# A change to a kernel

A Trainium2 kernel in Tile for eight cores. Each change is traced through the code before it is run; then its result is given, and at the end why.

## The inputs

From the reference program:

~~~python
kernel_name = 'mk_adaln_ffn_d1_seqx_r4_e15d12'
~~~

The reference program's inputs, by name, type and shape, before any split over the cores:

~~~text
x: bfloat16 [64, 64, 1024]
cond_128: bfloat16 [64, 128]
L0_cond_W0: bfloat16 [128, 128]
L0_cond_b0: bfloat16 [128]
L0_cond_W1: bfloat16 [128, 128]
L0_cond_b1: bfloat16 [128]
L0_cond_W2: bfloat16 [128, 8]
L0_cond_b2: bfloat16 [8]
L0_cond_weight: bfloat16 [8, 64, 64, 1]
L0_cond_bias_k: bfloat16 [8, 64]
L0_ffn_W: bfloat16 [1024, 1024]
L0_ffn_b: bfloat16 [1024]
L0_ffn_A: bfloat16 [64, 1024]
L0_ffn_B: bfloat16 [1024, 64]
L0_ffn_gate_w: bfloat16 [4, 1024]
L0_ffn_gate_b: bfloat16 [4]
~~~

## The kernel

This version passes the check below.

~~~python
from concourse import mybir, masks
import concourse.bass as bass
from concourse.libnrt import CoreAddress, logical_to_physical_core_id, get_dma_mask_from_physical
BF = mybir.dt.bfloat16
F32 = mybir.dt.float32
ACTF = mybir.ActivationFunctionType
ALU = mybir.AluOpType
AX = mybir.AxisListType
E = mybir.EngineType
CORES = ("core_a", "core_b", "hbm")
LOWEST = -3.0e38
SPAN = [(64, 65), (65, 67), (67, 71), (71, 72)]
def input_shard_spec():
    return {"x": (CORES, None, None), "cond_128": (CORES, None), "L0_ffn_W": ("hbm", None)}
def kernel(tc, ins, outs):
    nc = tc.nc
    out = outs[0][:, :, :].rearrange("(r g b) i f -> r g (b i) f", r=8, g=4)
    x = ins["x"][:, :, :].rearrange("(g b) i f -> g (b i) f", g=4)
    W = ins["L0_ffn_W"][:, :].rearrange("(r p) d -> p r d", p=128)
    row = lambda n: ins[n][:].rearrange("(o k) -> o k", o=1)
    col = lambda n: ins[n][:].rearrange("(p o) -> p o", o=1)
    steps = [(g, h0, 256) for g0 in (0, 2) for j in (0, 256) for g in (g0, g0 + 1) for h0 in (j, j + 512)]
    NST = len(steps)
    with (
        tc.sbuf_pool(name="const", bufs=1) as const,
        tc.sbuf_pool(name="small", bufs=2) as small,
        tc.psum_pool(name="psm", bufs=1) as psm,
        tc.psum_pool(name="ptp", bufs=3) as ptp,
        tc.psum_pool(name="py", bufs=2) as py,
        tc.psum_pool(name="po", bufs=2) as po,
        tc.manual_schedule(),
    ):
        T = lambda shape, name, dt=BF: const.tile(shape, dt, name=name)
        condT, w0, w1, w2 = T([128, 8], "condT"), T([128, 128], "w0"), T([128, 128], "w1"), T([128, 8], "w2")
        b0, b1, b2 = T([128, 1], "b0"), T([128, 1], "b1"), T([1, 8], "b2")
        wk, bk = T([128, 4, 64], "wk"), T([128, 4], "bk")
        xs = [T([128, 1024], f"xs{g}") for g in range(4)]
        wnr = [T([128, 1024], f"wn{r}") for r in range(4)]
        agn, gb4, gb = T([68, 1024], "agn"), T([1, 4], "gb4"), T([128, 72], "gb")
        bn, BT = T([128, 8, 64], "bn"), T([65, 1024], "BT")
        rcv = [T([128, 8, steps[s][2]], f"rcv{s}") for s in range(NST)]
        osb = [T([128, steps[s][2]], f"osb{s}") for s in range(NST)]
        ident, ones = T([128, 128], "ident"), T([128, 512], "ones")
        D, Gbd = T([128, 16], "D"), [T([128, 128], f"Gbd{g}") for g in range(4)]
        S, w2x, b2x = T([68, 8], "S"), T([128, 8, 16], "w2x"), T([1, 8, 16], "b2x")
        ones16, ones128 = T([128, 128], "ones16"), T([128, 128], "ones128")
        zT = [T([65, 128], f"zT{g}") for g in range(4)]
        cm = [T([128, 9], f"cm{g}", F32) for g in range(4)]
        floor, dummy = T([128, 8], "floor", F32), T([128, 1], "dummy", F32)
        agT = T([128, 8, 72], "agT")
        WT = [T([128, 2, 2, 8, 128], f"WT{j}") for j in range(2)]
        yT = [T([128, 8, 128], f"yT{g}") for g in range(4)]
        gbc = T([128, 4, 128], "gbc")
        halves = {nc.scalar: nc.scalar.partition_id() % 2}
        nc.sync.dma_start(out=condT[:], in_=ins["cond_128"][:, :].rearrange("b d -> d b"))
        nc.sync.dma_start(out=w0[:], in_=ins["L0_cond_W0"][:, :])
        nc.gpsimd.dma_start(out=b1[:], in_=col("L0_cond_b1"))
        nc.sync.dma_start(out=b0[:], in_=col("L0_cond_b0"))
        nc.sync.dma_start(out=w1[:], in_=ins["L0_cond_W1"][:, :])
        nc.sync.dma_start(out=w2[:], in_=ins["L0_cond_W2"][:, :])
        nc.sync.dma_start(out=b2[:], in_=row("L0_cond_b2"))
        nc.vector.memset(ones[:, 0:128], 1.0)
        nc.vector.memset(ones[:, 128:512], 1.0)
        nc.sync.dma_start(out=wk[:], in_=ins["L0_cond_weight"][:, :, :, :].rearrange("k (o c) i u -> (k o) c (i u)", c=4))
        masks.make_identity(nc, ident[:])
        nc.gpsimd.dma_start(out=agn[64:68, :], in_=ins["L0_ffn_gate_w"][:, :])
        nc.gpsimd.dma_start(out=wnr[0][:], in_=W[:, 0])
        nc.gpsimd.dma_start(out=wnr[1][:], in_=W[:, 1])
        cc_ctx = tc.collective(replica_groups=[list(range(8))], shared_outs=[r[:] for r in rcv] + [w[:] for w in WT], sems=NST + 4)
        cc = cc_ctx.__enter__()
        nc.sync.dma_start(out=gb4[:], in_=row("L0_ffn_gate_b"))
        nc.sync.dma_start(out=bk[:], in_=ins["L0_cond_bias_k"][:, :].rearrange("k (o c) -> (k o) c", c=4))
        nc.sync.dma_start(out=xs[0][:], in_=x[0])
        nc.sync.dma_start(out=agn[0:64, :], in_=ins["L0_ffn_A"][:, :])
        nc.sync.dma_start(out=BT[64:65, :], in_=row("L0_ffn_b"))
        nc.sync.dma_start(out=wnr[2][:], in_=W[:, 2])
        nc.sync.dma_start(out=bn[:], in_=ins["L0_ffn_B"][:, :].rearrange("(p q) j -> p q j", p=128))
        nc.scalar.activation(dummy[:], ones[:, 0:1], ACTF.Gelu)
        nc.vector.memset(ones16[:], 1.0 / 16)
        nc.vector.memset(ones128[:], 1.0 / 128)
        for g in range(4):
            nc.vector.memset(Gbd[g][:], 0.0)
        nc.vector.memset(gb[:], 0.0)
        nc.vector.memset(floor[:], LOWEST)
        for g in range(4):
            nc.vector.memset(zT[g][64:65, :], 1.0)
            nc.vector.memset(cm[g][:], LOWEST)
        halves[nc.vector] = nc.vector.partition_id() % 2
        with nc.allow_low_precision("0/1 entries"):
            nc.vector.tensor_reduce(D[:], ident[:].rearrange("p (m o) -> p o m", m=8), axis=AX.X, op=ALU.add)
        for k, (a, b) in enumerate(SPAN):
            nc.vector.tensor_copy(S[:, a - 64:b - 64], ident[0:68, 64 + k:65 + k].to_broadcast([68, b - a]))
        warm = po.tile([128, 512], F32, name="op")
        def keep_warm(n, times=1):
            for _ in range(times):
                nc.tensor.matmul(warm[:, 0:n], ones[:, 0:128], ones[:, 0:n], start=True, stop=True)
        V, A = nc.vector.tensor_copy, nc.scalar.copy
        def w_turn(rc):
            src = wnr[rc]
            tp = ptp.tile([128, 8, 128], BF, name="tp")
            for c in range(8):
                nc.tensor.transpose(tp[:, c, :], src[:, c * 128:(c + 1) * 128], ident[:])
            return tp
        def w_block(rc, eng):
            tp = w_turn(rc)
            w_out(rc, tp, eng)
        def w_out(rc, tp, eng):
            half = halves[nc.vector if eng == V else nc.scalar]
            eng(WT[rc // 2][:, rc % 2, bass.ds(half, 1)], tp[:].unsqueeze(1))
        def ag_block(eng):
            tp = ptp.tile([128, 8, 128], BF, name="tp")
            for c in range(8):
                nc.tensor.transpose(tp[:, c, 0:64], agn[0:64, c * 128:(c + 1) * 128], ident[0:64, 0:64])
            eng(agT[:, :, 0:64], tp[:, :, 0:64])
            gt = po.tile([128, 512], F32, name="op")
            for c in range(8):
                nc.tensor.matmul(gt[:, 8 * c:8 * c + 8], agn[:, c * 128:(c + 1) * 128], S[:], start=True, stop=True)
            nc.scalar.copy(agT[:, :, 64:72], gt[:, 0:64].rearrange("p (c n) -> p c n", c=8))
        def b_block(eng):
            tp = ptp.tile([128, 8, 128], BF, name="tp")
            for c in range(8):
                nc.tensor.transpose(tp[0:64, c, :], bn[:, c, :], ident[:])
            eng(BT[0:64, :].rearrange("j (p c) -> j c p", c=8), tp[0:64])
        keep_warm(128, 2)
        keep_warm(512, 4)
        keep_warm(128, 2)
        m1 = psm.tile([128, 512], F32, name="sm")
        nc.tensor.matmul(m1[:, 0:8], w0[:], condT[:], start=True, stop=True)
        keep_warm(128, 6)
        h1 = small.tile([128, 8], BF, name="h1")
        nc.scalar.activation(h1[:], m1[:, 0:8], ACTF.Gelu, bias=b0[:])
        m2 = py.tile([128, 512], F32, name="yp")
        nc.tensor.matmul(m2[:, 0:8], w1[:], h1[:], start=True, stop=True)
        h2 = small.tile([128, 8], BF, name="h2")
        nc.scalar.activation(h2[:], m2[:, 0:8], ACTF.Gelu, bias=b1[:])
        nc.scalar.activation(dummy[:], h2[:, 0:1], ACTF.Exp, scale=0.0)
        nc.vector.tensor_copy(w2x[:], w2[:].unsqueeze(2).to_broadcast([128, 8, 16]))
        nc.vector.tensor_copy(b2x[:], b2[:].unsqueeze(2).to_broadcast([1, 8, 16]))
        L = psm.tile([128, 512], F32, name="sm")
        Ls = py.tile([128, 512], F32, name="yp")
        keep_warm(128, 5)
        nc.tensor.matmul(L[:, 0:64].rearrange("p (b k) -> p b k", b=8), ones[0:1, 0:128], b2[:].unsqueeze(1).to_broadcast([1, 8, 8]), start=True, stop=False)
        for b in range(8):
            nc.tensor.matmul(L[:, 8 * b:8 * b + 8], h2[:, b:b + 1].to_broadcast([128, 128]), w2[:], start=False, stop=(b == 7))
        nc.tensor.matmul(Ls[:, 0:8], w2x[:].rearrange("p k n -> p (k n)"), h2[:], start=True, stop=False)
        nc.tensor.matmul(Ls[:, 0:8], b2x[:].rearrange("o k n -> o (k n)"), ones[0:1, 0:8], start=False, stop=True)
        mx = small.tile([128, 8], F32, name="mx")
        nc.vector.tensor_reduce(mx[:], L[:, 0:64].rearrange("p (b k) -> p b k", b=8), axis=AX.X, op=ALU.max)
        tt = small.tile([128, 8], F32, name="tt")
        nc.vector.tensor_sub(tt[:], Ls[:, 0:8], mx[:])
        ex = small.tile([128, 8], BF, name="ex")
        nc.scalar.activation(ex[:], tt[:], ACTF.Exp)
        for k, (a, b) in enumerate(SPAN):
            nc.gpsimd.tensor_copy(gb[0:1, a:b], gb4[:, k:k + 1].to_broadcast([1, b - a]))
        keep_warm(128, 4)
        w0p = w_turn(0)
        keep_warm(128, 2)
        R = small.tile([128, 8, 16], BF, name="R")
        nc.vector.tensor_mul(R[:], ex[:].unsqueeze(2).to_broadcast([128, 8, 16]), D[:].unsqueeze(1).to_broadcast([128, 8, 16]))
        w_out(0, w0p, A)
        sums = py.tile([128, 512], F32, name="yp")
        nc.tensor.matmul(sums[:, 0:8], ones16[:], ex[:], start=True, stop=True)
        rs = small.tile([128, 8], F32, name="rs")
        nc.vector.reciprocal(rs[:], sums[:, 0:8])
        gqt = psm.tile([128, 512], F32, name="sm")
        gq = gqt[:, 0:256].rearrange("p (c q o) -> p c q o", c=4, q=4)
        Rt = R[:].rearrange("p (q t) o -> p t q o", t=2)
        for t in range(2):
            for c in range(4):
                nc.tensor.matmul(gq[64 * t:64 * t + 64, c], wk[:, c, :], Rt[:, t], start=True, stop=True)
        gbt = po.tile([128, 512], F32, name="op")
        gbq = gbt[:].rearrange("p (c b o) -> p c b o", c=4, b=8)
        for c in range(4):
            nc.tensor.matmul(gbq[:, c], bk[:, c:c + 1].to_broadcast([128, 128]), R[:], start=True, stop=True)
        w1p = w_turn(1)
        Gv = lambda q, t: Gbd[q][64 * t:64 * t + 64, 64 * t:64 * t + 64].rearrange("p (o c) -> p c o", c=4)
        rst = rs[:].rearrange("p (q t) -> p t q", t=2)
        gbv = gbc[:].rearrange("p q (t o c) -> p c (q t) o", t=2, c=4)
        def scaled(q, t, eng):
            ps = slice(64 * t, 64 * t + 64)
            if eng is nc.vector:
                nc.vector.tensor_scalar(Gv(q, t), gq[ps, :, q, :], rs[ps, 2 * q + t:2 * q + t + 1], None, ALU.mult)
            else:
                nc.scalar.activation(Gv(q, t), gq[ps, :, q, :], ACTF.Copy, scale=rs[ps, 2 * q + t:2 * q + t + 1])
        scaled(0, 0, nc.vector)
        scaled(0, 1, nc.vector)
        nc.vector.tensor_mul(gbv[:, :, 0:2, :], gbq[:, :, 0:2, :], rs[:, 0:2].unsqueeze(1).unsqueeze(3).to_broadcast([128, 4, 2, 16]))
        def y_half(g, hf, act):
            gv = gbc[:, g, :].unsqueeze(1).to_broadcast([128, 4, 128])
            yp = py.tile([128, 512], F32, name="yp")
            yv = yp[:].rearrange("p (c t) -> p c t", c=4)
            if act:
                nc.tensor.matmul(yv, ones128[:], gv, start=True, stop=False)
            for c in range(4):
                nc.tensor.matmul(yp[:, c * 128:(c + 1) * 128], xs[g][:, (hf * 4 + c) * 128:(hf * 4 + c + 1) * 128], Gbd[g][:], start=not act, stop=not act or c == 3)
            if act:
                nc.scalar.copy(yT[g][:, hf * 4:hf * 4 + 4, :], yv)
            else:
                nc.vector.tensor_add(yT[g][:, hf * 4:hf * 4 + 4, :], yv, gv)
        def y_both(g):
            y_half(g, 0, False)
            y_half(g, 1, False)
        def z_scores(g):
            zp = py.tile([128, 512], F32, name="yp")
            nc.tensor.matmul(zp[:, 0:72], ones[:, 0:128], gb[:], start=True, stop=False)
            for c in range(8):
                nc.tensor.matmul(zp[:, 0:72], yT[g][:, c, :], agT[:, c, :], start=False, stop=(c == 7))
            nc.vector.tensor_tensor_scan(cm[g][:, 1:9], zp[:, 64:72], floor[:], LOWEST, ALU.max, ALU.max)
            zm = small.tile([128, 64], BF, name="zm")
            nc.vector.scalar_tensor_tensor(zm[:].rearrange("p (m j) -> p m j", m=8), cm[g][:, 0:8].unsqueeze(2).to_broadcast([128, 8, 8]), cm[g][:, 8:9],
                                           zp[:, 0:64].rearrange("p (m j) -> p m j", m=8), ALU.is_lt, ALU.mult)
            return zm
        def z_turn(g, zm):
            tp = py.tile([128, 512], F32, name="yp")
            nc.tensor.matmul(tp[0:64, 0:128], zm[:], ident[:], start=True, stop=True)
            nc.vector.tensor_copy(zT[g][0:64, :], tp[0:64, 0:128])
        def o_main(s, c0=0, c1=8, op=None):
            g, h0, n = steps[s]
            op = po.tile([128, 512], F32, name="op") if op is None else op
            for c in range(c0, c1):
                nc.tensor.matmul(op[:, 0:n].rearrange("p (i n) -> p i n", i=2), yT[g][:, c, :], WT[h0 % 512 // 256][:, :, h0 // 512, c, :], start=(c == 0), stop=False)
            return op
        def o_end(s, op, act):
            g, h0, n = steps[s]
            hs = slice(h0, h0 + n)
            if act:
                nc.tensor.matmul(op[:, 0:n], ident[:], xs[g][:, hs], start=False, stop=False)
            nc.tensor.matmul(op[:, 0:n], zT[g][:], BT[:, hs], start=False, stop=True)
            if act:
                nc.scalar.copy(osb[s][:], op[:, 0:n])
            else:
                nc.vector.tensor_add(osb[s][:], op[:, 0:n], xs[g][:, hs])
        for t in range(2):
            scaled(1, t, nc.scalar)
        w_out(1, w1p, V)
        y_half(0, 0, False)
        y_half(0, 1, True)
        ag_block(V)
        nc.vector.tensor_mul(gbv[:, :, 2:8, :], gbq[:, :, 2:8, :], rs[:, 2:8].unsqueeze(1).unsqueeze(3).to_broadcast([128, 4, 6, 16]))
        b_block(A)
        zm = z_scores(0)
        def to_root(arm, s):
            r = arm.logical % 8
            if r != 0:
                tgt = logical_to_physical_core_id(arm.logical - r, arm.node_id_4)
                ca = CoreAddress.from_physical(tgt)
                m = get_dma_mask_from_physical(arm.pa.phys, tgt)
                cc.remote_dma(rcv[s][:, r, :], osb[s][:], remote_sem=cc.sems[s], pid=ca.pnc, routing_id=ca.rid, dma_engine_mask=m)
        def pool_arms(*work):
            for arm in tc.SwitchCoreId([E.Pool], n=128):
                r = arm.logical % 8
                tgt = logical_to_physical_core_id(arm.logical - r + (r ^ 1), arm.node_id_4)
                ca = CoreAddress.from_physical(tgt)
                m = get_dma_mask_from_physical(arm.pa.phys, tgt)
                back = get_dma_mask_from_physical(tgt, arm.pa.phys)
                for kind, k in work:
                    if kind == "send":
                        to_root(arm, k)
                        continue
                    if kind in ("load", "root load"):
                        if (r == 0) == (kind == "root load"):
                            nc.gpsimd.dma_start(out=xs[k][:], in_=x[k])
                        continue
                    half = r % 2 if kind == "give" else 1 - r % 2
                    piece = WT[k // 2][:, k % 2, half]
                    if kind == "give":
                        cc.remote_dma(piece, piece, remote_sem=cc.sems[NST + k], pid=ca.pnc, routing_id=ca.rid, dma_engine_mask=m)
                    else:
                        cc.wait_inc(cc.sems[NST + k], bin(back).count("1"), acquire=[piece])
        def finish(s, g_turn, zm, act=False):
            op = o_main(s, 0, 4)
            z_turn(g_turn, zm)
            o_main(s, 4, 8, op)
            o_end(s, op, act)
        def whole(s, act=False):
            o_end(s, o_main(s), act)
        pool_arms(("give", 0), ("give", 1))
        nc.gpsimd.dma_start(out=xs[1][:], in_=x[1])
        nc.gpsimd.dma_start(out=wnr[3][:], in_=W[:, 3])
        pool_arms(("take", 0), ("take", 1))
        p0 = o_main(0, 0, 5)
        z_turn(0, zm)
        o_main(0, 5, 8, p0)
        o_end(0, p0, False)
        whole(1)
        y_half(1, 0, False)
        y_half(1, 1, True)
        w_block(2, A)
        w_block(3, A)
        for q in range(2, 4):
            for t in range(2):
                scaled(q, t, nc.scalar)
        pool_arms(("root load", 2), ("root load", 3), ("send", 0), ("give", 2), ("send", 1), ("load", 2), ("load", 3), ("give", 3))
        zm = z_scores(1)
        finish(2, 1, zm)
        whole(3)
        pool_arms(("take", 2), ("take", 3))
        whole(4)
        whole(5)
        y_both(2)
        whole(6)
        zm = z_scores(2)
        whole(7)
        finish(8, 2, zm)
        y_both(3)
        whole(9)
        zm = z_scores(3)
        finish(10, 3, zm)
        for i in range(11, NST):
            whole(i)
        for arm in tc.SwitchCoreId([E.Pool, E.SP], n=128):
            r = arm.logical % 8
            if r == 0:
                cc.wait_entry_barrier(synchronizes=[])
                inc = 0
                for q in range(1, 8):
                    pq = logical_to_physical_core_id(arm.logical + q, arm.node_id_4)
                    inc += bin(get_dma_mask_from_physical(pq, arm.pa.phys)).count("1")
                for s in range(NST):
                    cc.wait_inc(cc.sems[s], inc, acquire=[rcv[s][:]])
                for s in range(NST):
                    g, h0, n = steps[s]
                    hs = slice(h0, h0 + n)
                    nc.sync.dma_start(out=out[0, g, :, hs], in_=osb[s][:])
                    nc.sync.dma_start(out=out[1:8, g, :, hs].rearrange("r p f -> p r f"), in_=rcv[s][:, 1:8, :])
            else:
                for s in range(2, NST):
                    to_root(arm, s)
        cc_ctx.__exit__(None, None, None)
~~~

## The check

Each version is built for the chip and then run in the instruction-level simulator with its race detector on. The run must end, and the outputs must be finite and agree with the reference within bounds. A version can fail by a data race, a semaphore race, a deadlock, NaN or inf, wrong values, a read of memory that it has not written, or a refusal by the build. The simulator fills memory that was never written with NaN and refuses most reads of bytes that still belong to an earlier tile. Tile gives a tile its slot at its first write; tiles of one tag take their slots in the order in which the code first writes them, while other ready work may be reordered; a deadlock over slots is found when the kernel is built.

## Change 1, to the kernel above

~~~diff
--- before.py
+++ after.py
@@ -19,7 +19,7 @@
     W = ins["L0_ffn_W"][:, :].rearrange("(r p) d -> p r d", p=128)
     row = lambda n: ins[n][:].rearrange("(o k) -> o k", o=1)
     col = lambda n: ins[n][:].rearrange("(p o) -> p o", o=1)
-    steps = [(g, h0, 256) for g0 in (0, 2) for j in (0, 256) for g in (g0, g0 + 1) for h0 in (j, j + 512)]
+    steps = [(g, h0, 256) for gs, j in (((0, 1, 2), 0), ((0, 1, 2), 256), ((3,), 0), ((3,), 256)) for g in gs for h0 in (j, j + 512)]
     NST = len(steps)
     with (
         tc.sbuf_pool(name="const", bufs=1) as const,
@@ -278,34 +278,34 @@
         nc.gpsimd.dma_start(out=xs[1][:], in_=x[1])
         nc.gpsimd.dma_start(out=wnr[3][:], in_=W[:, 3])
         pool_arms(("take", 0), ("take", 1))
-        p0 = o_main(0, 0, 5)
-        z_turn(0, zm)
-        o_main(0, 5, 8, p0)
-        o_end(0, p0, False)
-        whole(1)
-        y_half(1, 0, False)
-        y_half(1, 1, True)
+        def split(s, at, *between):
+            p = o_main(s, 0, at)
+            for f, *args in between:
+                f(*args)
+            o_main(s, at, 8, p)
+            o_end(s, p, False)
+        split(0, 5, (z_turn, 0, zm))
+        split(1, 4, (y_half, 1, 0, False), (y_half, 1, 1, True))
         w_block(2, A)
+        pool_arms(("root load", 2), ("root load", 3), ("send", 0), ("send", 1), ("load", 2), ("give", 2), ("load", 3))
+        zm = z_scores(1)
+        split(2, 6, (z_turn, 1, zm))
+        for t in range(2):
+            scaled(2, t, nc.scalar)
         w_block(3, A)
-        for q in range(2, 4):
-            for t in range(2):
-                scaled(q, t, nc.scalar)
-        pool_arms(("root load", 2), ("root load", 3), ("send", 0), ("give", 2), ("send", 1), ("load", 2), ("load", 3), ("give", 3))
-        zm = z_scores(1)
-        finish(2, 1, zm)
-        whole(3)
-        pool_arms(("take", 2), ("take", 3))
-        whole(4)
+        split(3, 4, (y_half, 2, 0, False), (y_half, 2, 1, True))
+        zm = z_scores(2)
+        split(4, 6, (z_turn, 2, zm))
+        for t in range(2):
+            scaled(3, t, nc.scalar)
         whole(5)
-        y_both(2)
+        pool_arms(("send", 2), ("give", 3), ("send", 3), ("take", 2), ("take", 3))
         whole(6)
-        zm = z_scores(2)
         whole(7)
-        finish(8, 2, zm)
-        y_both(3)
-        whole(9)
+        whole(8)
+        split(9, 4, (y_half, 3, 0, False), (y_half, 3, 1, False))
         zm = z_scores(3)
-        finish(10, 3, zm)
+        split(10, 6, (z_turn, 3, zm))
         for i in range(11, NST):
             whole(i)
         for arm in tc.SwitchCoreId([E.Pool, E.SP], n=128):
@@ -324,6 +324,6 @@
                     nc.sync.dma_start(out=out[0, g, :, hs], in_=osb[s][:])
                     nc.sync.dma_start(out=out[1:8, g, :, hs].rearrange("r p f -> p r f"), in_=rcv[s][:, 1:8, :])
             else:
-                for s in range(2, NST):
+                for s in range(4, NST):
                     to_root(arm, s)
         cc_ctx.__exit__(None, None, None)
~~~

### Trace

1. Hunks in order.
- `steps`: same tuple form with a new order. It drives `rcv[s]`, `osb[s]`, `cc.sems[s]`, the `WT` index and the output slices.
- Middle hunk: adds `split`, which holds one `op` bank open across other work (`po`, with `py` inside). `y_half` and `z_turn` for groups 1 to 3 move.
- `scaled(2)` and `scaled(3)` move later, so `gqt` (`psm`) lives longer.
- `w_block(3, A)` moves after the first mixed `pool_arms`. The give, send, load and take lists are regrouped.
- Last hunk: the tail send range becomes `range(4, NST)`.

2. Is `steps` still a full cover? ((0,1,2),0) gives s0=(0,0), s1=(0,512), s2=(1,0), s3=(1,512), s4=(2,0), s5=(2,512). ((0,1,2),256) gives s6=(0,256), s7=(0,768), s8=(1,256), s9=(1,768), s10=(2,256), s11=(2,768). Then s12=(3,0), s13=(3,512), s14=(3,256), s15=(3,768). That is 16 entries, four groups by four column blocks, each once. `NST` stays 16, so `sems=NST + 4` and the give semaphores 16 to 19 stay. Widths stay 256, so `rcv` and `osb` keep their sizes. The root's output loop unpacks the same tuple.

3. Does each step run once? Splits 0, 1, 2, 3, 4; whole 5, 6, 7, 8; split 9, split 10; whole 11 to 15. All 16 `osb` tiles are written once.

4. Is `yT[g]` written before its reader?
- s0 and s1 use `yT[0]`, from the unchanged earlier `y_half(0, ...)`.
- s2 uses `yT[1]`, from `split(1, 4, (y_half, 1, 0, False), (y_half, 1, 1, True))`.
- s4 uses `yT[2]`, from the calls inside split 3.
- s12 uses `yT[3]`, from the calls inside split 9.
Inside split 1, the outer `o_main(1)` reads group 0, so it does not depend on the group being built. Split 3 reads group 1, and split 9 also reads group 1. All closed.

5. Is `zT[g]` written before `o_end`? Split 0 calls `z_turn(0)` before its `o_end`; split 2 calls `z_turn(1)`, s2 being group 1; split 4 calls `z_turn(2)`, s4 being group 2. Split 10 calls `z_turn(3)`, and the first group-3 step is 12. The `zm` in each tuple is evaluated at the call, after its `z_scores(g)`: zm0, zm1, zm2, zm3. The tag has two slots. zm2 takes zm0's slot after `z_turn(0)`, and zm3 takes zm1's after `z_turn(1)`. Row 64 of `zT` is set by the early memset.

6. Do `Gbd[2]`, `Gbd[3]` and `gbc` exist in time? `scaled(2, t, nc.scalar)` stands before split 3; `scaled(3, ...)` stands before `whole(5)`, well ahead of split 9. `gbc` for q=2 and 3 comes from the unchanged 2:8 multiply. Could `gqt` be overwritten before the late reads? Tag `sm` has one buffer; m1 and L precede `gqt`, and nothing of that tag follows. `rs` is created once. A ScalarE read of `gqt`'s bank meets no other engine's access there later: the remaining TensorE writes go to `op`, `yp` and `tp` banks.

7. PSUM slots. `po` holds two. `split` opens one, and its inner functions allocate only from `py`, so no third `op` is demanded inside. Step s+2 needs step s evacuated, and that `tensor_add` on VectorE precedes. In split 3: PE does c=0..3 of op3, then `yp` for the first half (VectorE adds), `yp` for the second half (ScalarE copies), then c=4..7 and the z matmul, then VectorE adds `osb[3]`. VectorE meets the y add before the osb add, the same order as PE, so no cycle. `py` has two buffers, each tile evacuated by work written immediately after it. `ptp` has three; w2's and w3's tiles follow `w0p`, `w1p`, ag and b, all consumed earlier.

8. Does the open accumulation survive the interleaving? The start flag clears bits over one 2 KiB bank only, as the Trainium skill's PSUM page states. Op and yp are separate banks, one per tile. Within op, only c=0 has `start`, since the second call begins at c=4, 5 or 6. With act True, the `ones128` matmul starts the bank and the four column matmuls add; the last has stop. The bias is 128 × (1/128) × gv, unchanged in value. Closed.

9. Pool queue, first mixed arms: root load 2, 3; send 0, send 1, load 2, give 2, load 3. `osb[0]` and `osb[1]` are written by splits 0 and 1, above. Give 2 reads `WT[1][:, 0, half]`, written by `w_block(2, A)`, also above. For r=0: xs[2], xs[3], give 2. For r=3: send 0, send 1, load, give 2, load. Each core loads each xs once. The first reader of xs[2] is split 3 and of xs[3] is split 9; both are written after the arms.

10. Does `w_block(3, A)` after give 2 collide with it? It writes `WT[1][:, 1, ds(half)]`, the second dim-1 index; give 2 reads index 0. Even were the tile treated whole, ScalarE would merely await give 2, whose sources (`w_out` of 2, osb 0 and 1) come earlier. No cycle.

11. Second mixed arms: send 2, give 3, send 3, take 2, take 3. `osb[2]` and `osb[3]` come from splits 2 and 3. Give 3's source is `w_block(3)`, above. Could two partners wait on each other? Core 0's take 2 needs core 1's give 2, which stands in core 1's earlier arms. Take 3 needs the partner's give 3, which precedes any take of 2 or 3 there; takes 0 and 1 depend on gives issued earlier still. Send 3 needs split 3, hence xs[2], loaded by the previous arms. No circular wait.

12. Giving and taking now share one switch. In an even core give 3 reads half 0 and the takes cover half 1; in an odd core the halves swap. Within one arm they are disjoint. Across arms the regions overlap, but only one arm runs on a core; how Tile tracks alternatives is not printed. The load lists likewise write the same `xs[k]` from several arms.

13. First step that reads `WT[1]`: the one with h0%512//256 = 1, which is s6. Steps 0 to 5 have h0 of 0 or 512, so `WT[0]`, taken before split 0. `whole(6)` comes after the arms with `("take", 2), ("take", 3)`. `wait_inc(..., acquire=[piece])` orders the remote bytes.

14. Sends per semaphore: s=0, 1 in the first arms, 2, 3 in the second, 4 to 15 in `range(4, NST)`. Each of seven cores sends each s once, matching the root's `inc` over q=1..7. No duplicate and no gap; each sem has one wait.

15. Weighing: no fault found. `finish` and `y_both` become unused, harmlessly. The riskiest access is PE's read of `WT[1]` in `whole(6)`, closed by the takes in the arms just above it. What remains uncertain is combining give and take in one switch. The forecast is a pass.

Verdict before the run: it passes the check (chance of passing: 87 in 100).

### Result

The version passed the check.

## Why change 1 passed

A near version read memory that it had not written, or went out of bounds:

~~~text
concourse.bass_interp.WorkerFailure: Worker process crashed during simulation: 1 (exit code 1), 2 (exit code 1), 3 (exit code 1), 4 (exit code 1), 5 (exit code 1), 6 (exit code 1), 7 (exit code 1), 8 (exit code 1)
Worker 1 raised RuntimeError: Attempt to read data for sbuf tensor xs2_125 (id: 17) accessed memory that's uninitialized
(The other workers' errors are in this exception's `raised`, and on stderr.)
~~~

From that version to this one:

~~~diff
--- before.py
+++ after.py
@@ -288,4 +288,5 @@
         split(1, 4, (y_half, 1, 0, False), (y_half, 1, 1, True))
         w_block(2, A)
+        pool_arms(("root load", 2), ("root load", 3), ("send", 0), ("send", 1), ("load", 2), ("give", 2), ("load", 3))
         zm = z_scores(1)
         split(2, 6, (z_turn, 1, zm))
@@ -294,5 +295,4 @@
         w_block(3, A)
         split(3, 4, (y_half, 2, 0, False), (y_half, 2, 1, True))
-        pool_arms(("root load", 2), ("root load", 3), ("send", 0), ("send", 1), ("load", 2), ("give", 2), ("load", 3), ("give", 3))
         zm = z_scores(2)
         split(4, 6, (z_turn, 2, zm))
@@ -300,5 +300,5 @@
             scaled(3, t, nc.scalar)
         whole(5)
-        pool_arms(("take", 2), ("take", 3), ("send", 2), ("send", 3))
+        pool_arms(("send", 2), ("give", 3), ("send", 3), ("take", 2), ("take", 3))
         whole(6)
         whole(7)
~~~

The easiest break is the move of group 2's first use. `split(3, 4, (y_half, 2, 0, False), (y_half, 2, 1, True))` makes TensorE read `xs[2]`, and the only writers of `xs[2]` are the entries `("root load", 2)` for r=0 and `("load", 2)` for the other seven cores. Tile tracks dependencies in the order in which the code writes accesses, so a read that precedes every write has nothing to wait for.

In this version `pool_arms(("root load", 2), ... ("load", 2), ("give", 2), ("load", 3))` stands before `zm = z_scores(1)` and split 2, hence before split 3. In the near version the same arms stood after split 3. Its message, "sbuf tensor xs2_125 ... accessed memory that's uninitialized", names the tensor; the only read of `xs[2]` written above the late arms is the `y_half(2, ...)` matmul in split 3. All eight workers crashed, as expected when both load kinds come late.

Moving the arms ahead of `w_block(3, A)` would put give 3 before the write of its source, so `("give", 3)` moved to the second arms, after that block and before `whole(6)`, the first step that reads `WT[1]`. There `("take", 2), ("take", 3)` only declare counts; the later reads of the acquired pieces wait. Sends 0 to 3 plus `range(4, NST)` still give each of semaphores 0 to 15 one send from each of the seven cores other than the root.

The trace in hindsight. The forecast was right. Step 9 decided it: "The first reader of xs[2] is split 3", with the loading arms written above it. Step 15 ranked the `WT[1]` read in `whole(6)` as riskiest, while the near version broke at `xs[2]`; that is a ranking, and step 9 had closed the real place. Step 10 covers `w_block(3, A)` now standing after give 2, step 11 the new place of give 3, and step 13 the takes above `whole(6)`.

Step 10 names osb 0 and 1 among give 2's sources; they are the sources of sends 0 and 1, which stand ahead of give 2 in the arms, and give 2 reads only its piece of `WT[1]`.

Step 12 left open how Tile treats a give and takes on overlapping pieces in different arms; the clean run settles that this arrangement builds and passes in the simulator, and nothing about the chip.

To carry over. When a compute step is pulled earlier in a Tile kernel, check that the code writes every load of its operands, in every core's arm, above its first read; and when a send moves with those loads, check that its source is still written above it.
